# A change to a kernel

A Trainium2 kernel in raw Bass. Each change is traced through the code before it is run; then its result is given, and at the end why.

## The inputs

From the reference program:

~~~python
kernel_name = 'mk_adj_preln_d1_adj_r2_369c6d'
~~~

The reference program's inputs, by name, type and shape:

~~~text
x: float32 [64, 128, 128]
adj: float32 [64, 128, 128]
L0_gnn_w_se: float32 [3, 128]
L0_gnn_b_se: float32 [3]
L0_gnn_conv1_w: float32 [128, 128, 1]
L0_gnn_bn1_g: float32 [128]
L0_gnn_bn1_b: float32 [128]
L0_gnn_bn1_m: float32 [128]
L0_gnn_bn1_v: float32 [128]
L0_gnn_conv2_w: float32 [128, 128, 17]
L0_gnn_bn2_g: float32 [128]
L0_gnn_bn2_b: float32 [128]
L0_gnn_bn2_m: float32 [128]
L0_gnn_bn2_v: float32 [128]
L0_gnn_w_msg: float32 [128, 128]
L0_gnn_b_msg: float32 [128]
L0_gnn_w_ih: float32 [384, 256]
L0_gnn_b_ih: float32 [384]
L0_gnn_w_hh: float32 [384, 128]
L0_gnn_b_hh: float32 [384]
~~~

## The kernel

This version passes the check below. Parts that the changes do not touch are left out, as marked.

~~~python
from contextlib import ExitStack
import concourse.bass as bass
from concourse import mybir
F32 = mybir.dt.float32
F32R = mybir.dt.float32r
ALU = mybir.AluOpType
ACT = mybir.ActivationFunctionType
P = 128
NB = 64
GB = 8
NG = NB // GB
GW = GB * P
NCH = 2
# ... lines 14 to 31 left out
NBLK = NT + 10
SUBS = [
    [BB, BB + 1, BB + 2, BB + 3, W16], [BA, BA + 1, BA + 2, BA + 3, W16], [BC, BC + 1, BC + 2, BC + 3],
    [AB, AB + 1, AB + 2, AB + 3, W16], [AA, AA + 1, AA + 2, AA + 3, W16], [AC, AC + 1, AC + 2, AC + 3],
    [CB, CB + 1, CB + 2, CB + 3], [CA, CA + 1, CA + 2, CA + 3], [CC, CC + 1, CC + 2, CC + 3],
]
MW = P + 4
SLOT = 32
KD = 16
(G1, G2, B1, B2, M1, M2, V1, V2, BIR, BIZ, BIN, BHR, BHZ, BHN,
 SC1, SC2, C1B, C2B, HR, HZ, HN, HALVES) = range(22)
NPAR = 14
def gnn_kernel(nc, x_first, x_nm, x_t, adj_t, w_in, w_conv, w_gate, par_in, row_in, bias_in, ln_rows, slot_rows, out):
    ctx = ExitStack()
    with ctx:
        def sb(name, shape, dt=F32):
            return ctx.enter_context(nc.sbuf_tensor(name, shape, dt))
        def sem(name):
            return ctx.enter_context(nc.semaphore(name))
        ident = sb("ident", [P, P])
        idle = sb("idle", [P, CW], F32R)
        par = sb("par", [P, 24])
        neg_half = sb("neg_half", [P, GB])
        right_rows = sb("right_rows", [P, 2, CW], F32R)
        row_hi = right_rows[0:33, 1, 0:3 * MW]
        row = sb("row", [P, 3 * MW], F32R)
        ones = sb("ones", [P, P], F32R)
        bias = sb("bias", [P, MW])
        wt_hi = sb("wt_hi", [P, NBLK, P], F32R)
        wt_lo = sb("wt_lo", [P, NBLK, P], F32R)
        w_a = sb("w_a", [P, P + MW])
        xin = sb("xin", [P, GB, P])
        stats = sb("stats", [P, GB, 6])
        mv = sb("mv", [P, GB, 2])
        vpe = sb("vpe", [P, GB])
        rstd = sb("rstd", [P, GB])
        nmr = sb("nmr", [P, GB])
        scale = sb("scale", [P, 2, GB])
        hf = [sb(f"hf{i}", [P, GW]) for i in range(2)]
# ... lines 71 to 77 stand in the diff
        vtu = sb("vtu", [P, 2, 2, VN, GB])
        v_hi = sb("v_hi", [P, 9, VPAD, GB], F32R)
        v_lo = sb("v_lo", [P, 9, VPAD, GB], F32R)
# ... lines 81 to 86 stand in the diff
        ssq = sb("ssq", [P, GB, 3])
        sq = sb("sq", [P, GB])
        slots = sb("slots", [P, 2, GB, SLOT], F32R)
        turned = sb("turned", [P, GB, SLOT], F32R)
        rows = sb("rows", [P, 4, P], F32R)
        msg = sb("msg", [P, GB, P])
        mask = sb("mask", [P, GB, P])
        aff = sb("aff", [P, GB, P])
        n_hi = sb("n_hi", [P, P, GB], F32R)
        n_lo = sb("n_lo", [P, P, GB], F32R)
        xts = [sb(f"xt{i}", [P, GW]) for i in range(3)]
        hn = xts[2][:].rearrange("p (j c) -> p j c", c=P)
        gn = [sb(f"gn{c}", [P, CW]) for c in range(NCH)]
        gate = sb("gate", [P, 8, CW])
        gr, gz, gd, ob = ([gate[:, 2 * i + c, :] for c in range(NCH)] for i in range(4))
        early = gate[:].rearrange("p k n -> p (k n)")
        w2 = sb("w2", [P, TAPS, P])
        col_ln = w2[:, 0:2 * GB, :].rearrange("p (k j) c -> p k (j c)", k=2)
        wg = early[:, 0:9 * P].rearrange("p (k c) -> p k c", c=P)
        fb = early[:, 9 * P:17 * P].rearrange("p (k c) -> p k c", c=P)
        fbb = early[:, 17 * P:21 * P].rearrange("p (k c) -> p k c", c=P)
        fab = early[:, 21 * P:29 * P].rearrange("p (k r c) -> p k r c", r=2, c=P)
        ps = ctx.enter_context(nc.psum_tensor("ps", [P, 8, CW], F32))
        x_landed, xh_landed, xa_landed, wa_landed, w2a_landed, w2b_landed, wg_landed, par_landed, row_landed, bias_landed, mask_landed = (
            sem("x_landed"), sem("xh_landed"), sem("xa_landed"), sem("wa_landed"), sem("w2a_landed"), sem("w2b_landed"),
            sem("wg_landed"), sem("par_landed"), sem("row_landed"), sem("bias_landed"), sem("mask_landed"))
        xt_landed = [sem(f"xt_landed{i}") for i in range(3)]
        rows_stored, col_landed = sem("rows_stored"), sem("col_landed")
        out_stored = [sem(f"out_stored{c}") for c in range(NCH)]
        pair_landed = [sem(f"pair_landed{r}") for r in range(2)]
        pair_summed = [sem(f"pair_summed{r}") for r in range(2)]
        out_filled = sem("out_filled")
        out_added = [sem(f"out_added{c}") for c in range(NCH)]
        idle_set = sem("idle_set")
        pool_set, ident_ready, pool_par, par_ready, row_ready, pads_set = (
            sem("pool_set"), sem("ident_ready"), sem("pool_par"), sem("par_ready"), sem("row_ready"),
            sem("pads_set"))
        row_split, sums_ready, wt_hi_ready, wt_lo_ready = (
            sem("row_split"), sem("sums_ready"), sem("wt_hi_ready"), sem("wt_lo_ready"))
# ... lines 126 to 128 left out
        half_stats, mv_first, vpe_first, rstd_first, hn_first, h_hi_first = (
            sem("half_stats"), sem("mv_first"), sem("vpe_first"), sem("rstd_first"), sem("hn_first"), sem("h_hi_first"))
        ht_ps, hf_ready, hg_ready, h_lo_ready = (
            sem("ht_ps"), sem("hf_ready"), sem("hg_ready"), sem("h_lo_ready"))
        conv1_ps, c_ready, u_ready, vtb_ready, vtu_ready = (
            sem("conv1_ps"), sem("c_ready"), sem("u_ready"), sem("vtb_ready"), sem("vtu_ready"))
# ... lines 135 to 155 left out
        BY_TRANSPOSE = 1
# ... lines 157 to 195 left out
        def distances(engine, g):
            engine.wait_ge(s_ready, 2 * g + 2)
            if g <= BY_TRANSPOSE + 1:
                upto(engine, rows_ps, g)
            else:
                engine.wait_ge(turned_ready, g - 1 - BY_TRANSPOSE)
# ... lines 202 to 230 left out
        def _(sp):
# ... lines 232 to 250 left out
            def factor_loads(g):
                done = g - 1 - BY_TRANSPOSE
# ... lines 253 to 281 left out
            for g in range(1, NG):
                if g > BY_TRANSPOSE:
# ... lines 284 to 305 left out
        def _(pool):
# ... lines 307 to 357 left out
            pool.wait_ge(row_split, 2)
# ... lines 359 to 361 left out
            pool.tensor_tensor(row[32:33, :], row_raw[32:33, :], row_hi[32:33, :], ALU.subtract).then_inc(row_split, 1)
# ... lines 363 to 365 left out
            pool.wait_ge(row_split, 3)
# ... lines 367 to 370 left out
                if g + 1 < NG:
                    ln_scale(g + 1)
                    pool.wait_ge(scale_ready, g)
                distances(pool, g)
                pool.wait_ge(out_filled, 16 * g)
                for c in range(NCH):
                    pool.wait_ge(out_ready, NCH * (g - 1) + c + 1)
                    pool.dma_start(out[g - 1, :, cols(c)], ob[c], accum_op=ALU.add).then_inc(out_added[c], 16)
        @block.scalar
        def _(act):
            act.dma_start(par[:, 0:NPAR], par_in).then_inc(par_landed, 16)
            act.dma_start(row_raw[0:1, :], row_in).then_inc(row_landed, 16)
            act.dma_start(row_raw[32:33, :], row_in).then_inc(row_landed, 16)
            def lot_high(n):
                source, first, count = LOTS[n]
                if n == 0:
                    act.wait_ge(wa_landed, 16)
                elif n == 1:
                    act.wait_ge(w2b_landed, 16)
                elif n == 2:
                    act.wait_ge(sums_ready, 3)
                elif n == 5:
                    act.wait_ge(pair_summed[0], 16)
                elif n == 6:
                    act.wait_ge(w2a_landed, 16)
                elif n == 8:
                    act.wait_ge(pair_summed[1], 16)
                elif n == 11:
                    act.wait_ge(wg_landed, 16)
                act.activation(wt_hi[:, first:first + count, :], source, ACT.Copy).then_inc(wt_hi_ready, 1)
            def ln_rows_first(g, tiles):
                act.wait_ge(rstd_ready, g + 1)
                upto(act, ht_ps, NCH * g)
                for j in tiles:
                    last = act.activation(hn[:, j, :], xin[:, j, :], ACT.Identity, bias=nmr[:, j:j + 1],
                                          scale=rstd[:, j:j + 1])
                if j == GB - 1:
                    last.then_inc(hn_ready, NCH)
            def h_rows_first():
                for c, src in ((0, 6), (1, 7)):
                    act.wait_ge(ht_ps, c + 1)
                    act.activation(h_hi[0][:, cols(c)], bank(src), ACT.Relu).then_inc(h_hi_first, 1)
            def hf_rows_first():
                for c, src in ((0, 6), (1, 7)):
                    act.wait_ge(h_lo_ready, c + 1)
                    act.activation(hf[0][:, cols(c)], bank(src), ACT.Relu).then_inc(hf_ready, 1)
            def by_graphs(g, c, src):
                upto(act, msg_ps, g)
                act.activation(hg[:, :, c * HALF:(c + 1) * HALF], bank(src).rearrange("p (n b) -> p b n", b=GB),
                               ACT.Relu).then_inc(hg_ready, 1)
            def h_high(g, c):
                act.wait_ge(hf_ready, NCH * g + c + 1)
                upto(act, z_ps, NCH * (g - 2) + c + 1)
                act.activation(h_hi[g % 2][:, cols(c)], hf[g % 2][:, cols(c)], ACT.Copy).then_inc(h_hi_ready, 1)
            def graphs_of(g, c):
                act.wait_ge(msg_ps, g)
                act.activation(hg[:, :, c * HALF:(c + 1) * HALF],
                               hf[g % 2][:, cols(c)].rearrange("p (n b) -> p b n", b=GB),
                               ACT.Copy).then_inc(hg_ready, 1)
            def h_rows(g, c, src):
                act.wait_ge(ht_ps, NCH * g + c + 1)
                upto(act, diff_ready, NCH * (g - 2) + c + 1)
                upto(act, z_ps, NCH * (g - 2) + c + 1)
                act.activation(h_hi[g % 2][:, cols(c)], bank(src), ACT.Relu)
                act.activation(hf[g % 2][:, cols(c)], bank(src), ACT.Relu).then_inc(hf_ready, 1)
            def conv1_rows(g, c, src):
                act.wait_ge(conv1_ps, NCH * g + c + 1)
                if c == 0:
                    upto(act, u_ready, g)
                    upto(act, v_lob_ready, 2 * g)
                act.activation(cp[:, 4 + c * HALF:4 + (c + 1) * HALF, :],
                               bank(src).rearrange("p (n b) -> p n b", b=GB), ACT.Relu,
                               bias=par[:, C1B:C1B + 1], scale=par[:, SC1:SC1 + 1]).then_inc(c_ready, 1)
            def v_high_b(g, part):
                if part == 0:
                    act.wait_ge(c_ready, NCH * g + NCH)
                    upto(act, conv2_ps, 9 * g)
                    act.activation(v_hi[:, 0, 1:1 + VN, :], cp[:, every(3, VN, 4), :],
                                   ACT.Copy).then_inc(v_hib_ready, 1)
                    return
                act.wait_ge(vtb_ready, 2 * g + 2)
                act.activation(v_hi[:, 1:3, 1:1 + VN, :], vtb[:], ACT.Copy).then_inc(v_hib_ready, 1)
            def v_high_u(g, part):
                hi = v_hi[:, 3:9].rearrange("p (u v) l b -> p u v l b", v=3)
                if part == 0:
                    act.wait_ge(u_ready, g + 1)
                    upto(act, conv2_ps, 9 * g)
                    act.activation(hi[:, :, 0, 1:1 + VN, :], u[:, :, every(1, VN), :],
                                   ACT.Copy).then_inc(v_hiu_ready, 1)
                    return
                act.wait_ge(vtu_ready, 2 * g + 2)
                for i in range(2):
                    act.activation(hi[:, i, 1:3, 1:1 + VN, :], vtu[:, i], ACT.Copy).then_inc(v_hiu_ready, 1)
# ... lines 464 to 472 left out
            def messages(g, first=0):
                act.wait_ge(msg_ps, g + 1)
                upto(act, slots_ready, g)
                both = ps[:, first:first + 3, 0:3 * MW].rearrange("p k (b d) -> p k b d", d=MW)
                act.activation(s_sb[:, 0:6, :].rearrange("p (k b) d -> p k b d", b=3), both[:, 0:2, :, P:MW],
                               ACT.Copy).then_inc(s_ready, 1)
                act.activation(s_sb[:, 6:8, :], both[:, 2, 0:2, P:MW], ACT.Copy).then_inc(s_ready, 1)
                if g == 0:
                    slots_first(0)
                upto(act, nmp_ps, NCH * g)
                act.activation(msg[:, 0:6, :].rearrange("p (k b) d -> p k b d", b=3), both[:, 0:2, :, 0:P],
                               ACT.Relu).then_inc(msg_ready, 1)
                act.activation(msg[:, 6:8, :], both[:, 2, 0:2, 0:P], ACT.Relu).then_inc(msg_ready, 1)
# ... lines 486 to 512 left out
            def exponent(g):
# ... lines 514 to 517 left out
                if g > BY_TRANSPOSE:
# ... lines 519 to 525 left out
            def n_high(g, c, src):
                act.wait_ge(nmp_ps, NCH * g + c + 1)
                upto(act, z_ps, NCH * g)
                act.activation(n_hi[:, :, 4 * c:4 * c + 4], bank(src).rearrange("p (b n) -> p n b", n=P),
# ... lines 530 to 535 left out
                act.wait_ge(ghn_ps, NCH * g + c + 1)
                upto(act, out_ready, NCH * (g - 1) + c + 1)
                act.activation(gn[c][:], bank(3), ACT.Identity, bias=par[:, HN:HN + 1],
                               scale=0.5).then_inc(ghn_ready, 1)
            def reset_rows(g, c):
                act.wait_ge(r_ps, NCH * g + c + 1)
                upto(act, rg_ready, NCH * (g - 1) + c + 1)
                act.activation(gr[c], bank(4), ACT.Tanh, bias=par[:, HR:HR + 1], scale=0.5).then_inc(r_ready, 1)
            def update_rows(g, c):
                act.wait_ge(z_ps, NCH * g + c + 1)
                upto(act, zd_ready, NCH * (g - 1) + c + 1)
                act.activation(gz[c], bank(6), ACT.Tanh, bias=par[:, HZ:HZ + 1], scale=0.5).then_inc(z_ready, 1)
            def part_ghn(p):
                act.wait_ge(ghn_ps, LAST + p)
                act.wait_ge(out_ready, LAST - 1)
                act.activation(part_of(gn, p), part_bank(p, 0), ACT.Identity, bias=par[:, HN:HN + 1],
                               scale=0.5).then_inc(ghn_ready, 1)
            def part_reset(p):
                act.wait_ge(r_ps, LAST + p)
                act.activation(part_of(gr, p), part_bank(p, 1), ACT.Tanh, bias=par[:, HR:HR + 1],
                               scale=0.5).then_inc(r_ready, 1)
            def part_update(p):
                act.wait_ge(z_ps, LAST + p)
                act.activation(part_of(gz, p), part_bank(p, 3), ACT.Tanh, bias=par[:, HZ:HZ + 1],
                               scale=0.5).then_inc(z_ready, 1)
                act.wait_ge(diff_ready, LAST - 1)
                act.wait_ge(z_ready, LAST + p)
                act.activation(hf[0][:, PART_COLS[p]], part_of(gz, p), ACT.Identity, bias=par[:, HALVES:HALVES + 1],
                               scale=-0.5).then_inc(stay_ready, 1)
            def part_candidate(p):
                act.wait_ge(v_ready, LAST + p)
                act.activation(part_of(gn, p), part_of(gn, p), ACT.Tanh,
                               bias=par[:, BIN:BIN + 1]).then_inc(cand_ready, 1)
            def candidate(g, c):
                act.wait_ge(v_ready, NCH * g + c + 1)
                act.activation(gn[c][:], gn[c][:], ACT.Tanh, bias=par[:, BIN:BIN + 1]).then_inc(cand_ready, 1)
            act.wait_ge(row_landed, 32)
            act.wait_ge(row_ready, 2)
            act.activation(row[0:1, :], row_raw[0:1, :], ACT.Copy).then_inc(row_split, 1)
            act.activation(row_hi[32:33, :], row_raw[32:33, :], ACT.Copy).then_inc(row_split, 1)
# ... lines 576 to 602 stand in the diff
            lot_high(11)
            factor_rows(0)
            lot_high(12)
            exponent(0)
            m_shared(0, 2)
            n_high(0, 0, 5)
            n_high(0, 1, 7)
            act.wait_ge(pool_par, 8)
            ghn_rows(0, 0)
            xc_high(0)
            reset_rows(0, 0)
            update_rows(0, 0)
            ln_rows_first(1, range(4, GB))
            candidate(0, 0)
            h_rows(1, 0, 0)
            h_rows(1, 1, 1)
            by_graphs(1, 0, 0)
            by_graphs(1, 1, 1)
            conv1_rows(1, 0, 2)
            conv1_rows(1, 1, 7)
            ghn_rows(0, 1)
            v_high_b(1, 0)
            v_high_b(1, 1)
            messages(1)
            v_high_u(1, 0)
            v_high_u(1, 1)
            reset_rows(0, 1)
            for g in range(1, NG):
                ahead = g + 1 < NG
                update_rows(g - 1, 1)
                if g == 1:
                    m_shared(g, 0)
                candidate(g - 1, 1)
                if g > 1:
                    m_shared(g, 0)
                if g <= BY_TRANSPOSE:
                    factor_rows(g)
                    exponent(g)
                    m_shared(g, 1)
# ... lines 642 to 657 left out
                if g > BY_TRANSPOSE:
# ... lines 659 to 665 left out
                if ahead:
                    conv1_rows(g + 1, 0, 0)
                    conv1_rows(g + 1, 1, 7 if g <= BY_TRANSPOSE else 1)
                    v_high_b(g + 1, 0)
                    v_high_b(g + 1, 1)
                if ahead:
# ... lines 672 to 675 left out
                    v_high_u(g + 1, 0)
                    v_high_u(g + 1, 1)
# ... lines 678 to 692 left out
        def _(dve):
# ... lines 694 to 733 left out
            def h_low(g, c):
# ... lines 735 to 739 left out
                dve.tensor_tensor(h_lo[g % 2][:, cols(c)], hf[g % 2][:, cols(c)], h_hi[g % 2][:, cols(c)],
                                  ALU.subtract).then_inc(h_lo_ready, 1)
# ... lines 742 to 756 left out
            def h_low_first(c, src):
                dve.wait_ge(h_hi_first, c + 1)
                dve.scalar_tensor_tensor(out=h_lo[0][:, cols(c)], in0=bank(src), scalar=0.0,
                                         in1=h_hi[0][:, cols(c)], op0=ALU.max,
                                         op1=ALU.subtract).then_inc(h_lo_ready, 1)
            def level1(g):
                dve.wait_ge(c_ready, NCH * g + NCH)
                upto(dve, v_lou_ready, 3 * g)
                n = UPAD - 1
                dve.tensor_tensor(u[:, 0, 0:n, :], cp[:, every(0, n), :], cp[:, every(1, n), :], ALU.subtract)
                dve.tensor_tensor(u[:, 1, 0:n, :], cp[:, every(2, n), :], cp[:, every(1, n), :],
                                  ALU.subtract).then_inc(u_ready, 1)
            def level2_b(g, i):
                if i == 0:
                    dve.wait_ge(c_ready, NCH * g + NCH)
                    upto(dve, v_lob_ready, 2 * g)
                dve.tensor_tensor(vtb[:, i], cp[:, every(1 + 4 * i, VN, 4), :], cp[:, every(3, VN, 4), :],
                                  ALU.subtract).then_inc(vtb_ready, 1)
            def level2_u(g):
                dve.wait_ge(u_ready, g + 1)
                odd = u[:, :, every(1, VN), :]
                dve.tensor_tensor(vtu[:, :, 0], u[:, :, every(0, VN), :], odd, ALU.subtract).then_inc(vtu_ready, 1)
                dve.tensor_tensor(vtu[:, :, 1], u[:, :, every(2, VN), :], odd, ALU.subtract).then_inc(vtu_ready, 1)
            def v_low_b(g, part):
                upto(dve, conv2_ps, 9 * g)
                dve.wait_ge(v_hib_ready, 2 * g + 1 + part)
                if part:
                    dve.tensor_tensor(v_lo[:, 1:3, 1:1 + VN, :], vtb[:], v_hi[:, 1:3, 1:1 + VN, :],
                                      ALU.subtract).then_inc(v_lob_ready, 1)
                    return
                dve.tensor_tensor(v_lo[:, 0, 1:1 + VN, :], cp[:, every(3, VN, 4), :], v_hi[:, 0, 1:1 + VN, :],
                                  ALU.subtract).then_inc(v_lob_ready, 1)
            def v_low_u(g, part):
                hi = v_hi[:, 3:9].rearrange("p (u v) l b -> p u v l b", v=3)
                lo = v_lo[:, 3:9].rearrange("p (u v) l b -> p u v l b", v=3)
                dve.wait_ge(v_hiu_ready, 3 * g + 1 + part)
                if part == 0:
                    dve.tensor_tensor(lo[:, :, 0, 1:1 + VN, :], u[:, :, every(1, VN), :], hi[:, :, 0, 1:1 + VN, :],
                                      ALU.subtract).then_inc(v_lou_ready, 1)
                else:
                    i = part - 1
                    dve.tensor_tensor(lo[:, i, 1:3, 1:1 + VN, :], vtu[:, i], hi[:, i, 1:3, 1:1 + VN, :],
                                      ALU.subtract).then_inc(v_lou_ready, 1)
            def join_b(g, t):
                if t == 0:
                    dve.wait_ge(mbs_ready, 3 * g + 1)
                    upto(dve, y_ready, 7 * (g - 1) + 1)
                dve.wait_ge(conv2_ps, 9 * g + 2 + t)
                dve.scalar_tensor_tensor(out=mb[:, :, t, :], in0=quarter(1 + t), scalar=par[:, SC2:SC2 + 1],
# ... lines 806 to 811 stand in the diff
                dve.tensor_tensor(y[:].rearrange("p (j s b) -> p j s b", s=2, b=GB),
                                  hf[g % 2][:].rearrange("p (j s b) -> p j s b", s=2, b=GB),
                                  mb[:].rearrange("p l t b -> p (l t) b").unsqueeze(2).broadcast_to(
                                      [P, HALF, 2, GB]), ALU.add).then_inc(y_ready, 1)
            def y_at(s):
                return y[:].rearrange("p (l t s b) -> p l t s b", t=2, s=2, b=GB)[:, :, :, s, :]
            def add_shared(g, s):
                dve.wait_ge(mbs_ready, 3 * g + 2 + s)
                dve.wait_ge(y_ready, 7 * g + 1)
                dve.tensor_tensor(y_at(s), y_at(s),
                                  mbs[1 + s][:].rearrange("p (l b) -> p l b", b=GB).unsqueeze(2).broadcast_to(
                                      [P, QUART, 2, GB]), ALU.add).then_inc(y_ready, 1)
            def join_y(g, s, t):
                dve.wait_ge(conv2_ps, 9 * g + 3 * (1 + s) + 2 + t)
                dve.wait_ge(y_ready, 7 * g + 2 + 3 * s)
                at = y_at(s)[:, :, t, :]
                dve.scalar_tensor_tensor(out=at, in0=quarter(1 + t), scalar=par[:, SC2:SC2 + 1], in1=at,
                                         op0=ALU.mult, op1=ALU.add).then_inc(y_ready, 1)
            def xc_low(g, c):
                dve.wait_ge(xc_hi_ready, NCH * g + c + 1)
                upto(dve, z_ps, NCH * (g - 1) + c + 1)
                dve.scalar_tensor_tensor(out=xc_lo[:, cols(c)], in0=y[:, cols(c)], scalar=0.0, in1=xc_hi[:, cols(c)],
                                         op0=ALU.max, op1=ALU.subtract).then_inc(xc_lo_ready, 1)
            def raw_messages(g):
                dve.wait_ge(msg_ps, g + 1)
                dve.wait_ge(bias_landed, 16)
                dve.wait_ge(slots_ready, g)
                both = ps[:, 0:3, 0:3 * MW].rearrange("p k (b d) -> p k b d", d=MW)
                to = s_sb[:, 0:6, :].rearrange("p (k b) d -> p k b d", b=3)
                dve.tensor_tensor(to, both[:, 0:2, :, P:MW],
                                  bias[:, P:MW].unsqueeze(1).unsqueeze(1).broadcast_to([P, 2, 3, MW - P]),
                                  ALU.add).then_inc(s_ready, 1)
                dve.tensor_tensor(s_sb[:, 6:8, :], both[:, 2, 0:2, P:MW],
                                  bias[:, P:MW].unsqueeze(1).broadcast_to([P, 2, MW - P]), ALU.add).then_inc(s_ready, 1)
                dve.wait_ge(nmp_ps, NCH * g)
                to = msg[:, 0:6, :].rearrange("p (k b) d -> p k b d", b=3)
                dve.tensor_tensor(to, both[:, 0:2, :, 0:P],
                                  bias[:, 0:P].unsqueeze(1).unsqueeze(1).broadcast_to([P, 2, 3, P]),
                                  ALU.add).then_inc(raw_ready, 1)
                dve.tensor_tensor(msg[:, 6:8, :], both[:, 2, 0:2, 0:P],
# ... lines 852 to 857 left out
            def n_low(g, c, src):
# ... lines 859 to 861 left out
                dve.tensor_tensor(n_lo[:, :, bs], bank(src).rearrange("p (b n) -> p n b", n=P), n_hi[:, :, bs],
# ... lines 863 to 871 left out
            def turn(g):
                done = g - 1 - BY_TRANSPOSE
# ... lines 874 to 939 left out
            dve.memset(idle[:].bitcast(F32), 0.0).then_inc(idle_set, 1)
            dve.memset(cp[:, 0:4, :], 0.0).then_inc(pads_set, 1)
            dve.memset(cp[:, 4 + P:CPAD, :], 0.0).then_inc(pads_set, 1)
            for v in (v_hi, v_lo):
                dve.memset(v[:, :, 0:1, :].bitcast(F32), 0.0).then_inc(pads_set, 1)
                dve.memset(v[:, :, 1 + VN:VPAD, :].bitcast(F32), 0.0).then_inc(pads_set, 1)
            dve.wait_ge(xh_landed, 16)
            for j in range(4):
                last = stats_of(0, j)
            last.then_inc(half_stats, 1)
            dve.wait_ge(half_stats, 1)
            some_moments(slice(0, 4))
            ln_first(0, slice(0, 4))
            dve.wait_ge(x_landed, 16)
            for j in range(4, GB):
                last = stats_of(0, j)
            last.then_inc(stats_ready, 1)
            dve.wait_ge(stats_ready, 1)
            some_moments(slice(4, GB))
            ln_first(1, slice(4, GB))
            dve.wait_ge(rstd_first, 1)
            hn_rows_first(slice(0, 4))
            dve.wait_ge(rstd_first, 2)
            offset(slice(6, GB))
            hn_rows_first(slice(4, 6))
            lot_low(0)
            dve.wait_ge(w2a_landed, 16)
            dve.tensor_tensor(fb[:, 0:4, :], w2[:, 0:8:2, :], w2[:, 1:8:2, :], ALU.add).then_inc(sums_ready, 1)
            h_low_first(0, 6)
            h_low_first(1, 7)
            dve.wait_ge(w2b_landed, 16)
            dve.tensor_tensor(fb[:, 4:8, :], w2[:, 8:16:2, :], w2[:, 9:16:2, :], ALU.add).then_inc(sums_ready, 1)
            dve.wait_ge(sums_ready, 2)
            dve.tensor_tensor(fbb, fb[:, 0:8:2, :], fb[:, 1:8:2, :], ALU.add).then_inc(sums_ready, 1)
            dve.wait_ge(pads_set, 6)
            dve.wait_ge(c_ready, NCH)
            dve.tensor_copy(v_hi[:, 0, 1:1 + VN, :], cp[:, every(3, VN, 4), :]).then_inc(v_hib_ready, 1)
            lot_low(1)
            v_low_b(0, 0)
# ... lines 979 to 995 stand in the diff
            slots_low_first(1)
            lot_low(8)
            add_h(0)
            add_shared(0, 0)
            join_y(0, 0, 0)
            lot_low(9)
            join_y(0, 0, 1)
            lot_low(10)
            masked(0, 0)
            masked(0, 1)
            lot_low(11)
            add_shared(0, 1)
            lot_low(12)
            ln_stats(1, range(0, 4))
            n_low(0, 0, 5)
            n_low(0, 1, 7)
            join_y(0, 1, 0)
            join_y(0, 1, 1)
            ln_stats(1, range(4, GB))
            dve.wait_ge(stats_ready, 2)
            dve.wait_ge(hn_ready, NCH)
            some_moments(slice(0, GB))
            ln_first(2, slice(0, GB))
            xc_low(0, 0)
            xc_low(0, 1)
            ln_stats(2, range(0, 4))
            dve.wait_ge(rstd_first, 3)
            offset(slice(4, GB))
            dve.wait_ge(ht_ps, NCH)
            hn_rows_first(slice(0, 4))
            reset(0, 0)
            ln_stats(2, range(4, GB))
            change(0, 0)
            h_low(1, 0)
            h_low(1, 1)
            put_out(0, 0)
            moments(2)
            level2_b(1, 0)
            level2_b(1, 1)
            level1(1)
            v_low_b(1, 0)
            v_low_b(1, 1)
            level2_u(1)
            for part in range(3):
                v_low_u(1, part)
            reset(0, 1)
            for g in range(1, NG):
# ... lines 1043 to 1054 left out
                if g <= BY_TRANSPOSE:
# ... lines 1056 to 1066 left out
                if g <= BY_TRANSPOSE:
# ... lines 1068 to 1070 left out
                if g <= BY_TRANSPOSE:
# ... lines 1072 to 1091 left out
                if g > BY_TRANSPOSE:
# ... lines 1093 to 1096 left out
                if ahead:
                    level2_b(g + 1, 0)
                    level2_b(g + 1, 1)
                    level1(g + 1)
                    v_low_b(g + 1, 0)
                    v_low_b(g + 1, 1)
                if ahead:
                    reset(g, 0)
                    level2_u(g + 1)
                    update(g, 0)
                    raw_messages(g + 1)
                    for part in range(3):
                        v_low_u(g + 1, part)
# ... lines 1110 to 1129 left out
        def _(pe):
# ... lines 1131 to 1136 left out
                    pe.wait_ge(hn_first, c + 1)
                    if c:
                        pe.wait_ge(hn_ready, NCH)
                elif g == 1 and c == 0:
                    pe.wait_ge(hn_first, 3)
                else:
                    pe.wait_ge(hn_ready, NCH * g + c + 1)
                if g == 1:
                    if c == 0:
                        pe.wait_ge(mbs_ready, 3)
                    else:
                        pe.wait_ge(y_ready, 6)
                for j in range(4):
                    last = pe.transpose(ps[:, dst, j * P:(j + 1) * P], hn[:, 4 * c + j, :], ident[:])
                last.then_inc(ht_ps, 1)
            def conv1(g, c, dst):
                pe.wait_ge(h_lo_ready, NCH * g + c + 1)
                if c == 0:
                    if g == 1:
                        pe.wait_ge(y_ready, 7)
                    else:
                        upto(pe, mbs_ready, 3 * g)
                elif dst == 1:
                    pe.wait_ge(y_ready, 7 * g)
                else:
                    upto(pe, n_lo_ready, NCH * g)
                three(bank(dst), CONV1, h_hi[g % 2][:, cols(c)], h_lo[g % 2][:, cols(c)], True,
                      True).then_inc(conv1_ps, 1)
            def conv1_first(c, dst):
                h, low = h_hi[0][:, cols(c)], h_lo[0][:, cols(c)]
                pe.wait_ge(h_hi_first, c + 1)
                pe.wait_ge(wt_hi_ready, 1)
                pe.matmul(bank(dst), wt_hi[:, CONV1, :], h, start=True, stop=False)
                pe.wait_ge(wt_lo_ready, 1)
                pe.matmul(bank(dst), wt_lo[:, CONV1, :], h, start=False, stop=False)
                pe.wait_ge(h_lo_ready, c + 1)
                pe.matmul(bank(dst), wt_hi[:, CONV1, :], low, start=False, stop=True).then_inc(conv1_ps, 1)
            COUNTS = (3, 3, 2)
            def message_biases(first):
# ... lines 1176 to 1182 stand in the diff
                if g and biased:
                    message_biases(first)
                for k, count in enumerate(COUNTS):
                    for i in range(count):
                        last = pe.matmul(ps[:, first + k, i * MW:(i + 1) * MW], hg[:, 3 * k + i, :], w_a[:, P:P + MW],
                                         start=not biased, stop=not biased or i == count - 1)
                last.then_inc(msg_ps, 1)
            def factor_transposes(g):
                pe.wait_ge(slots_ready, g + 1)
                pe.wait_ge(c_ready, NCH * g + NCH)
                for k in range(4):
                    side, q = k % 2, k // 2
                    src = slots[:, side, 4 * q:4 * q + 4, :].rearrange("p b s -> p (b s)").bitcast(F32)
                    last = pe.transpose(ps[:, 7, k * P:(k + 1) * P], src, ident[:])
                last.then_inc(rows_ps, 1)
            def distance(g):
                if g > BY_TRANSPOSE:
                    pe.wait_ge(rows_landed, 80 * (g - BY_TRANSPOSE))
                    pe.wait_ge(v_ready, NCH * g)
                    pe.wait_ge(n_lo_ready, NCH * g)
                    for q in range(2):
                        last = pe.matmul(bank(5 + 2 * q), rows[:, 2 * q, :], right_rows[:, q, :], start=True, stop=True)
                    last.then_inc(dist_ps, 1)
                    return
                pe.wait_ge(rows_ready, g + 1)
                if g == 0:
                    pe.wait_ge(msg_ready, 2)
                upto(pe, v_ready, NCH * g)
                upto(pe, z_ready, NCH * g)
                for q in range(2):
                    for i in range(4):
                        rs = slice(SLOT * i, SLOT * i + KD)
                        last = pe.matmul(ps[:, 3 + i, q * P:(q + 1) * P], rows[rs, 2 * q, :], rows[rs, 2 * q + 1, :],
                                         start=True, stop=True)
                last.then_inc(dist_ps, 1)
            def gather(g, c, dst):
                pe.wait_ge(a_ready, NCH * g + c + 1)
                if c == 0:
                    pe.wait_ge(msg_ready, 2 * g + 2)
# ... lines 1222 to 1225 left out
            def sub_conv_first(q):
# ... lines 1227 to 1230 left out
                if i == 0:
                    pe.wait_ge(v_hib_ready, 1 + min(v, 1))
                    if v == 0:
                        pe.wait_ge(c_ready, 1)
# ... lines 1235 to 1280 left out
            def gates_h(g, c, ahead):
                h = (h_hi[g % 2][:, cols(c)], h_lo[g % 2][:, cols(c)])
                if c == 0 and g > BY_TRANSPOSE:
# ... lines 1284 to 1299 left out
            def n_last(g, c):
                return c == 0 and g > BY_TRANSPOSE
# ... lines 1302 to 1351 left out
                h = (h_hi[1][:, PART_COLS[p]], h_lo[1][:, PART_COLS[p]])
                if p == 1:
                    pe.wait_ge(ghn_ready, LAST)
                else:
                    pe.wait_ge(mbs_ready, 3 * NG)
                    pe.wait_ge(y_ready, 7 * NG)
                    pe.wait_ge(n_lo_ready, NCH * NG)
                three(part_bank(p, 0), HH(N), *h, True, True).then_inc(ghn_ps, 1)
            def part_inputs(p):
                first = HALF + (p - 1) * QUART
                nm = [n[:, first:first + QUART, :] for n in (n_hi, n_lo)]
                xc = (xc_hi[:, PART_COLS[p]], xc_lo[:, PART_COLS[p]])
                return nm, xc
            def part_gate(p, gate_no, dst, done):
                h = (h_hi[1][:, PART_COLS[p]], h_lo[1][:, PART_COLS[p]])
                nm, xc = part_inputs(p)
                if p == 1:
                    pe.wait_ge(z_ready if gate_no == Z else r_ready, LAST)
                three(part_bank(p, dst), HH(gate_no), *h, True, False)
                three(part_bank(p, dst), IH(gate_no, 1), *nm, False, False)
                pe.wait_ge(xc_lo_ready, NCH * NG)
                three(part_bank(p, dst), IH(gate_no, 0), *xc, False, True).then_inc(done, 1)
            def part_n(p):
                nm, xc = part_inputs(p)
                if p == 1:
                    pe.wait_ge(v_ready, LAST)
                three(part_bank(p, 2), IH(N, 1), *nm, True, False)
                three(part_bank(p, 2), IH(N, 0), *xc, False, True).then_inc(gin_ps, 1)
            def keep_busy(count):
                for _ in range(count):
                    pe.matmul(bank(1), idle[:, 0:P], idle[:], start=True, stop=True)
            pe.wait_ge(idle_set, 1)
            keep_busy(16)
            pe.wait_ge(ident_ready, 1)
            h_transpose(0, 0, 6)
            keep_busy(1)
            h_transpose(0, 1, 7)
            conv1_first(0, 0)
            conv1_first(1, 2)
# ... lines 1391 to 1401 stand in the diff
            factor_transposes(0)
            sub_conv_first(6)
            distance(0)
            sub_conv_first(7)
            sub_conv_first(8)
            gather(0, 0, 5)
            gather(0, 1, 7)
            gates_h(0, 0, True)
            gates_n(0, 0)
            gates_xc_first()
            gates_h(0, 1, True)
            h_transpose(1, 0, 0)
            h_transpose(1, 1, 1)
            gates_n(0, 1)
            conv1(1, 0, 2)
            conv1(1, 1, 7)
            xc_reset(0, 1)
            messages(1)
            xc_rest(0, 1)
            for g in range(1, NG):
                ahead = g + 1 < NG
                sub_conv(g, 0)
                sub_conv(g, 1)
                sub_conv(g, 2)
                if g <= BY_TRANSPOSE:
                    factor_transposes(g)
                sub_conv(g, 3)
                if g <= BY_TRANSPOSE:
                    distance(g)
                sub_conv(g, 4)
                sub_conv(g, 5)
                if g <= BY_TRANSPOSE:
                    gather(g, 0, 5)
                sub_conv(g, 6)
                if g <= BY_TRANSPOSE:
                    gather(g, 1, 7)
                sub_conv(g, 7)
                if g > BY_TRANSPOSE:
                    distance(g)
                sub_conv(g, 8)
                gates_h(g, 0, ahead)
                if g > BY_TRANSPOSE:
                    gather(g, 0, 5)
                    gather(g, 1, 7)
                if ahead:
                    conv1(g + 1, 0, 0)
                    conv1(g + 1, 1, 7 if g <= BY_TRANSPOSE else 1)
                if g <= BY_TRANSPOSE:
# ... lines 1450 to 1454 left out
                if ahead:
                    gates_h(g, 1, ahead)
                    messages(g + 1)
# ... lines 1458 to 1471 left out
def kernel(**inputs):
# ... lines 1473 to 1496 left out
    arrays["bias_in"] = np.broadcast_to(one, (P, MW))
# ... lines 1498 to 1507 left out
~~~

## The check

Each version is built for the chip and then run in the instruction-level simulator with its race detector on. The run must end, and the outputs must be finite and agree with the reference within bounds. A version can fail by a data race, a semaphore race, a deadlock, NaN or inf, wrong values, a read of memory that it has not written, or a refusal by the build. The simulator fills memory that was never written with NaN and refuses most reads of bytes that still belong to an earlier tile. The race detector takes semaphore waits and drains, with what follows from them, as order. Queue order serves between TensorE's matmuls and transposes, except in the row-tile case below; on another engine it does not order a compute instruction's write after an earlier compute instruction's read, whatever the distance. It also counts as data races, when nothing orders them, two engines on one PSUM bank and 32-partition quadrant, reads included; two matmuls from different row tiles of one tiling mode into one bank and quadrant; and two Pool instructions in which different Q7 cores both read or both write the same 16 partitions, the cores being counted from each operand's start partition. A wait on an engine's compute instruction covers its earlier compute instructions. Most reads of SBUF or PSUM bytes last written under another tensor's name are refused, padding included.

## Change 1, to the kernel above

~~~diff
--- before.py
+++ after.py
@@ -71,7 +71,6 @@
         h_hi = [sb(f"h_hi{i}", [P, GW], F32R) for i in range(2)]
         h_lo = [sb(f"h_lo{i}", [P, GW], F32R) for i in range(2)]
         hg = sb("hg", [P, GB, P])
-        row_raw = hg[0:33].rearrange("p b n -> p (b n)")[:, 0:3 * MW]
         cp = sb("cp", [P, CPAD, GB])
         u = sb("u", [P, 2, UPAD, GB])
         vtb = sb("vtb", [P, 2, VN, GB])
@@ -81,6 +80,7 @@
         mbs = [sb(f"mbs{i}", [P, QW]) for i in range(3)]
         mb = sb("mb", [P, QUART, 2, GB])
         y = sb("y", [P, GW])
+        row_raw = y[0:33, 0:3 * MW]
         xc_hi = sb("xc_hi", [P, GW], F32R)
         xc_lo = sb("xc_lo", [P, GW], F32R)
         s_sb = sb("s_sb", [P, GB, 4])
@@ -576,27 +576,29 @@
             lot_high(0)
             ln_rows_first(0, (6, 7))
             h_rows_first()
-            lot_high(1)
             act.wait_ge(pool_par, 5)
             act.wait_ge(pads_set, 2)
+            act.wait_ge(h_lo_ready, 1)
+            by_graphs(0, 0, 6)
             conv1_rows(0, 0, 0)
+            act.wait_ge(h_lo_ready, 2)
+            by_graphs(0, 1, 7)
             conv1_rows(0, 1, 2)
+            lot_high(1)
             lot_high(2)
             act.wait_ge(pads_set, 6)
-            hf_rows_first()
             lot_high(3)
             v_high_b(0, 1)
+            messages(0, 3)
             lot_high(4)
-            act.wait_ge(row_split, 3)
-            by_graphs(0, 0, 6)
-            by_graphs(0, 1, 7)
+            hf_rows_first()
             lot_high(5)
             v_high_u(0, 0)
             m_shared(0, 0)
-            for n in range(6, 11):
+            lot_high(6)
+            v_high_u(0, 1)
+            for n in range(7, 11):
                 lot_high(n)
-            v_high_u(0, 1)
-            messages(0, 3)
             slots_first(1)
             m_shared(0, 1)
             slots_first(2)
@@ -806,6 +808,8 @@
                                          in1=mbs[0][:].rearrange("p (l b) -> p l b", b=GB), op0=ALU.mult,
                                          op1=ALU.add).then_inc(mb_ready, 1)
             def add_h(g):
+                if g == 0:
+                    dve.wait_ge(row_split, 3)
                 dve.wait_ge(mb_ready, 2 * g + 2)
                 upto(dve, xc_lo_ready, NCH * g)
                 upto(dve, xc_hi_ready, NCH * g)
@@ -979,17 +983,17 @@
             level2_b(0, 0)
             level2_b(0, 1)
             lot_low(2)
+            v_low_b(0, 1)
             lot_low(3)
-            v_low_b(0, 1)
+            level1(0)
             lot_low(4)
-            level1(0)
+            v_low_u(0, 0)
+            level2_u(0)
             lot_low(5)
-            v_low_u(0, 0)
             join_b(0, 0)
+            v_low_u(0, 1)
             lot_low(6)
-            level2_u(0)
             lot_low(7)
-            v_low_u(0, 1)
             join_b(0, 1)
             slots_low_first(0)
             v_low_u(0, 2)
@@ -1176,7 +1180,8 @@
                 for k, count in enumerate(COUNTS):
                     pe.matmul(ps[:, first + k, 0:count * MW], ones[:], row[:, 0:count * MW], start=True, stop=False)
             def messages(g, first=0):
-                pe.wait_ge(c_ready, NCH * g + (NCH if g > BY_TRANSPOSE + 1 else 1))
+                if g:
+                    pe.wait_ge(c_ready, NCH * g + (NCH if g > BY_TRANSPOSE + 1 else 1))
                 pe.wait_ge(hg_ready, NCH * g + NCH)
                 upto(pe, y_ready, 7 * g)
                 biased = g <= BY_MATMUL
@@ -1391,11 +1396,10 @@
             pe.wait_ge(row_split, 3)
             pe.wait_ge(row_ready, 4)
             message_biases(3)
-            keep_busy(2)
+            messages(0, 3)
             sub_conv_first(0)
             sub_conv_first(1)
             sub_conv_first(2)
-            messages(0, 3)
             sub_conv_first(3)
             sub_conv_first(4)
             sub_conv_first(5)
~~~

### Trace

1. The hunks in order.
- Hunk 1: the alias `row_raw` on `hg[0:33]` is removed.
- Hunk 2: `row_raw = y[0:33, 0:3 * MW]`, 396 columns of `y`.
- Hunk 3 (ACT start): `by_graphs(0, c)` moves ahead of each `conv1_rows(0, c)`, behind new waits `h_lo_ready` 1 and 2. `act.wait_ge(row_split, 3)` goes. `lot_high(1)` and `hf_rows_first()` move later. `messages(0, 3)` moves to just after `v_high_b(0, 1)`. `v_high_u(0, 1)` moves to after `lot_high(6)`. It touches, among others, banks 3 to 7, `hg`, `hf[0]`, `s_sb`, `msg`.
- Hunk 4: `add_h(0)` waits `row_split` 3.
- Hunk 5 (DVE start): the `lot_low`, `level` and `v_low` calls are reordered.
- Hunk 6: PE `messages` drops its `c_ready` wait for g = 0.
- Hunk 7: `keep_busy(2)` goes, and PE `messages(0, 3)` moves ahead of `sub_conv_first(0)`.

2. The alias. The two ACT DMAs write `row_raw` partitions 0 and 32. The ACT copies read them behind `row_landed` 32, and the Pool subtract reads them behind `row_split` 2 and gives the third increment. All accesses go under the name `y`. The first overwrite is `add_h(0)`, now behind `row_split` 3, which covers all three readers. With the alias gone from `hg`, `by_graphs` has no earlier reader to wait for, so the loss of the ACT wait is harmless.

3. Banks 6 and 7, read by two engines. The Trainium skill, "PSUM — Partial Sum Buffer", states that two engines on one bank and quadrant collide, reads included. `h_low_first(0, 6)` on DVE reads bank 6 and raises `h_lo_ready` to 1, and `by_graphs(0, 0, 6)` waits for 1. Bank 7 pairs the same way with 2. `hf_rows_first` keeps its own `h_lo_ready` waits. The PE transposes are covered by `ht_ps` in `h_rows_first`.

4. Later PE writes into banks 6 and 7. `hf_rows_first` now comes after ACT `messages(0, 3)`. `factor_transposes(0)` writes bank 7 behind `slots_ready` 1. That count rests on `slots_low_first` and `slots_first`, whose bodies are left out. `slots_first(0)` sits inside ACT `messages`, so it now precedes the bank 7 read. `slots_first(1)` and `slots_first(2)` still follow that read on ACT. DVE `slots_low_first(1)` is the last such call printed, after `slots_low_first(0)`. If `slots_ready` rises only after the later parts, a wait on `slots_first(1)` covers the read, since a wait on an engine's compute instruction covers its earlier compute instructions. The deciding line is not printed. PE also runs `sub_conv_first(3)` to `(5)` first. Their `AB`, `AA` and `AC` weights come from lots above 4, whose `wt_hi_ready` increments follow `hf_rows_first`, so a wait on 6 or more would cover the read as well. `distance(0)` writes banks 3 to 6 behind `rows_ready` 1 and `msg_ready` 2, and `factor_rows(0)` comes far after `hf_rows_first` on ACT.

5. The dropped `c_ready` wait. With `first=3`, PE writes banks 3, 4 and 5. `conv1_rows(0, ·)` reads banks 0 and 2, so no bank is shared. `hg` is read behind `hg_ready` 2. `w_a` is covered through `lot_high(0)`, which waits `wa_landed` 16, and `conv1_first` waits `wt_hi_ready` 1. `keep_busy` writes bank 1 only and carries no wait.

6. ACT `messages(0, 3)` waits `msg_ps` 1. PE needs `hg_ready` 2, given earlier on ACT, plus `row_split` 3 and `row_ready` 4 from Pool. It also needs `conv1_first(1, 2)` to be done, which rests on `h_lo_ready` 2 from DVE. The ACT copies that feed `row_split` come first on ACT. The `sub_conv_first` calls now follow, so no cycle runs through them. Whether `sub_conv_first(0..2)` writes banks 3 to 5 is left out. In the passing order those calls sat between `message_biases(3)` and the accumulating matmuls, so a `start=True` write there would have spoiled the sums. ACT reads these banks earlier than before, which only shortens the hold.

7. A cycle around `lot_high(1)` and `lot_high(2)`? DVE order is `lot_low(0)`, `h_low_first` twice, the sums (`sums_ready` 3), the `c_ready` 2 wait, the copy, `lot_low(1)`. ACT runs `conv1_rows` twice, raising `c_ready` to 2, then `lot_high(1)` (`w2b_landed`) and `lot_high(2)` (`sums_ready` 3). All of these are met. The lots still rise in the order 0 to 12, so `wt_hi_ready` keeps its meaning.

8. The interleave of ACT and DVE, run by hand.
- DVE `level2_b(0, 0)` and `(0, 1)` give `vtb_ready` 2, then `lot_low(2)` needs high lot 2, which is done.
- ACT `lot_high(3)`, then `v_high_b(0, 1)` waits `vtb_ready` 2 and gives `v_hib_ready` 2.
- DVE `v_low_b(0, 1)` waits 2, then `lot_low(3)`, then `level1(0)` gives `u_ready` 1.
- ACT `messages`, `lot_high(4)`, `hf_rows_first`, `lot_high(5)` (`pair_summed[0]`), `v_high_u(0, 0)` (`u_ready` 1) gives `v_hiu_ready` 1.
- DVE `lot_low(4)`, `v_low_u(0, 0)`, `level2_u(0)` gives `vtu_ready` 2, `lot_low(5)`.
- ACT `m_shared(0, 0)` gives `mbs_ready` 1 after the first `conv2_ps`. The B sub-convolution uses blocks `BB` to `BB + 3` and `W16` with `v_hi[:, 0]`. In the old order it ran before `lot_high(6)` too, so it needs lots up to 5 at most. On DVE, `lot_low(5)` still precedes `join_b(0, 0)`.
- DVE `join_b(0, 0)` waits `conv2_ps` 2, that is `sub_conv_first(1)` with `BA` blocks. Before the change it stood ahead of `lot_low(6)`, and it still does. `v_low_b(0, 1)` is earlier than before.
- ACT `lot_high(6)`, `v_high_u(0, 1)` (`vtu_ready` 2) gives `v_hiu_ready` 2 and 3.
- DVE `v_low_u(0, 1)` waits 2, then `lot_low(6)`, `lot_low(7)`, `join_b(0, 1)`.
Each wait finds its producer ahead of it.

9. `slots_first(0)` now runs early on ACT. Its body is left out. If it waits on a DVE or Pool step fed by `s_ready`, the DVE side `slots_low_first(0)` comes late and would close a cycle. In the old order it stood directly after the `s_sb` copies and before `slots_low_first(0)` could finish, which suggests a wait on `s_ready`, not on a step fed by it. This cannot be settled from the printed lines.

10. Same-engine reads on DVE. `level2_u(0)` reads `u` behind `u_ready` 1. `v_low_u(0, 0)` reads `u` behind `v_hiu_ready` 1, which follows `u_ready` 1. `v_low_u(0, 1)` reads `vtu` through `v_hiu_ready` 2, which follows `vtu_ready` 2. `v_low_b(0, 1)` reads `vtb` through `v_hib_ready` 2. `hf[0]` is read by `add_h(0)` behind `mb_ready` 2. That follows `mbs_ready` 1 from `m_shared(0, 0)`, which is after `hf_rows_first` on ACT.

11. Lifetimes of aliased sources. `lot_high(1)` reads `w2` later than before, and `col_ln` and the `pair_summed` work may write nearby. Those DMA waits are left out. A wait counted on `wt_hi_ready` or `wt_lo_ready` keeps its order, because the lot sequence is unchanged.

12. Weighing. No printed line shows a race or a cycle. The riskiest printed new access is the write of `y` over `row_raw` in `add_h(0)`, closed by `dve.wait_ge(row_split, 3)`. Next come the bank 6 and 7 reads in `by_graphs`, closed by the `h_lo_ready` waits. The remaining doubt is a bank conflict between the later `hf_rows_first` and PE writes whose waits are left out. The forecast is that the version passes.

Verdict before the run: it passes the check (chance of passing: 66 in 100).

### Result

The version passed the check. It also gave the right result on a Trainium2 chip.

## Why change 1 passed

A near version failed with a data race:

~~~text
PsumBankConflict: PSUM bank conflict (core 0): DVE READ(ps) and the earlier Activation READ(ps) both use PSUM bank 6, partitions 0-31, and nothing orders them: the earlier instruction is Activation instruction #10 and engine DVE is only synchronized with Activation instructions through #9.
Prior Instruction I-504 : ACT Activation out=[dt.float32@hg_set:[[1024, 128], [128, 8], [1, 64]]] in=[dt.float32@ps_set+3072:[[4096, 128], [1, 8], [8, 64]], 0, 1, 0] func=ActivationFunctionType.Relu  update:S[hg_ready]++1
[cut]
~~~

From that version to this one:

~~~diff
--- before.py
+++ after.py
@@ -411,5 +411,4 @@
                     act.wait_ge(ht_ps, c + 1)
                     act.activation(h_hi[0][:, cols(c)], bank(src), ACT.Relu).then_inc(h_hi_first, 1)
-                    by_graphs(0, c, src)
             def hf_rows_first():
                 for c, src in ((0, 6), (1, 7)):
@@ -580,5 +579,9 @@
             act.wait_ge(pool_par, 5)
             act.wait_ge(pads_set, 2)
+            act.wait_ge(h_lo_ready, 1)
+            by_graphs(0, 0, 6)
             conv1_rows(0, 0, 0)
+            act.wait_ge(h_lo_ready, 2)
+            by_graphs(0, 1, 7)
             conv1_rows(0, 1, 2)
             lot_high(1)
@@ -1178,5 +1181,6 @@
                     pe.matmul(ps[:, first + k, 0:count * MW], ones[:], row[:, 0:count * MW], start=True, stop=False)
             def messages(g, first=0):
-                pe.wait_ge(c_ready, NCH * g + (NCH if g > BY_TRANSPOSE + 1 else 1))
+                if g:
+                    pe.wait_ge(c_ready, NCH * g + (NCH if g > BY_TRANSPOSE + 1 else 1))
                 pe.wait_ge(hg_ready, NCH * g + NCH)
                 upto(pe, y_ready, 7 * g)
~~~

The likeliest break was moving `by_graphs(0, c, src)` forward. It reads PSUM banks 6 and 7 on ACT, and `h_low_first` reads the same banks on DVE. The Trainium skill, "PSUM — Partial Sum Buffer", states that two engines on one bank and quadrant collide, reads included. The message applies the same rule.

Before the change, `by_graphs` followed `hf_rows_first`, which waits for `h_lo_ready` 1 and 2. The change moves it ahead of that call and adds `act.wait_ge(h_lo_ready, 1)` before `by_graphs(0, 0, 6)` and `act.wait_ge(h_lo_ready, 2)` before `by_graphs(0, 1, 7)`. Those counts come from `h_low_first(0, 6)` and `h_low_first(1, 7)`, so each ACT read starts after DVE's read of that bank.

The near version called `by_graphs(0, c, src)` inside `h_rows_first`, directly after the activation that increments `h_hi_first`. I-504 is that call for c = 0: it writes `hg_set`, updates `hg_ready`, and reads `ps_set+3072`, which is 6 × 512, bank 6. The DVE reader is cut from the message and is likely `h_low_first(0, 6)`. Its wait, `dve.wait_ge(h_hi_first, c + 1)`, covers Activation instructions through #9, and I-504 is #10. Both reads could therefore be in bank 6 together. The near version on a chip: not run.

The trace in hindsight. Step 3 decided it, pairing `by_graphs` with `h_low_first` through `h_lo_ready` 1 and 2. Step 12 ranked this below the `row_raw` overwrite, yet the near version failed at bank 6.

Step 7 gives the DVE order as "`h_low_first` twice, the sums". The first of the three adds, behind `w2a_landed`, precedes `h_low_first(0, 6)`, and two follow. No cycle results.

Steps 4, 6, 8, 9, 10 and 11 rested partly on left-out lines: `slots_ready`, the lots of `sub_conv_first`, the source of `row_ready`, `m_shared`, `slots_first`, the weight DMA waits. The pass settles those doubts for the check: no bank conflict from the later `hf_rows_first`, no cycle through `slots_first(0)`.

To carry over. When a PSUM read moves earlier on one engine, list the waits it inherited from the instructions it used to follow. Then check that every other engine's access to that bank and quadrant, reads included, is still ordered against it by a semaphore.
